# A change to a kernel

A Trainium2 kernel in raw Bass. Each change is traced through the code before it is run; then its result is given, and at the end why.

## The inputs

The reference program's inputs, by name, type and shape:

~~~text
x: float32 [8, 256, 256]
ctx_512: float32 [8, 1601, 64]
L0_xattn_Wq: float32 [2048, 256]
L0_xattn_w_kc_q: float32 [16, 128, 192]
L0_xattn_w_kc_kv: float32 [16, 128, 64]
L0_xattn_W_qr: float32 [16, 192, 64]
L0_xattn_W_kr: float32 [16, 64, 64]
L0_xattn_Wo: float32 [256, 2048]
L0_ffn_W_r: float32 [256, 1]
L0_ffn_b_r: float32 [1]
L0_ffn_W1: float32 [256, 1024]
L0_ffn_b1: float32 [1024]
L0_ffn_W2: float32 [1024, 256]
L0_ffn_b2: float32 [256]
L0_ffn_position_ids: int32 [4, 512]
L0_ffn_cache_position: int32 [512]
L1_xattn_Wq: float32 [256, 256]
L1_xattn_Wkv_expand: float32 [512, 64]
L1_xattn_Wout: float32 [256, 256]
L1_ffn_Wg: float32 [256, 8]
L1_ffn_W1: float32 [8, 256, 352]
L1_ffn_W3: float32 [8, 256, 352]
L1_ffn_W2: float32 [8, 352, 256]
L1_ffn_sw1: float32 [256, 352]
L1_ffn_sw3: float32 [256, 352]
L1_ffn_sw2: float32 [352, 256]
~~~

## The kernel

This version passes the check below. Parts that the changes do not touch are left out, as marked.

~~~python
from contextlib import ExitStack
import numpy as np
import concourse.bass as bass
from concourse import mybir
ALU = mybir.AluOpType
ACT = mybir.ActivationFunctionType
F32 = mybir.dt.float32
F16 = mybir.dt.float16
BF16 = mybir.dt.bfloat16
U32 = mybir.dt.uint32
AX = mybir.AxisListType
P = 128
BF_NP = mybir.dt.np(BF16)
B, S, D = 8, 256, 256
L = 1601
ST = S // P
NT = B * ST
DK = D // P
H0, K0, DC, DCQ, R0 = 16, 128, 64, 192, 64
LT = -(-L // P)
# ... lines 21 to 26 stand in the diff
SHIFT_ROWS = 16
SHIFT_MUL = 1.0 / (SHIFT_ONE * SHIFT_ROWS)
LN_1024 = float(np.log(1024.0))
LIVE = []
def new_semaphore(nc, name):
    LIVE.append(nc.alloc_semaphore(name))
    return LIVE[-1]
def clear_semaphores(nc):
    nc.all_engine_barrier()
    nc.clear_and_free_semaphores(list(LIVE))
# ... lines 37 to 45 left out
def rstd_refined(nc, link, rstd, root, agg, tmp):
# ... lines 47 to 49 left out
    link(nc.vector.scalar_tensor_tensor(out=tmp, in0=var, scalar=EPS, in1=tmp, op0=ALU.add, op1=ALU.mult))
    link(nc.vector.tensor_scalar(tmp, tmp, -0.5, 1.5, ALU.mult, ALU.add))
    link(nc.vector.tensor_tensor(rstd, rstd, tmp, ALU.mult))
def phase_weights(nc, ctx, t, keep):
    def sb(name, shape, dt=F32):
        return ctx.enter_context(nc.sbuf_tensor(name, shape, dt))
    def sem(name):
        return new_semaphore(nc, name)
    wqk = sb("a_wqk", [P, H0 * (D + DCQ)])
    wq = wqk[:, 0:H0 * D].rearrange("p (h d) -> p h d", h=H0)
    wkcq = wqk[:, H0 * D:H0 * (D + DCQ)].rearrange("p (h q) -> p h q", h=H0)
    w2p = wqk[:, 0:H0 * DK * DCQ].bitcast(F16).rearrange("p (h t q) -> p h t q", h=H0, t=2)
    wqr = sb("a_wqr", [HALF, H0, 2, R0])
# ... lines 63 to 66 left out
    w2 = sb("a_w2", [P, H0, DK * DCQ])
    rT = sb("a_rT", [R0, H0, DCQ + DC])
    m = sb("a_m", [HALF, H0, 2, DC])
    m2 = w2[0:HALF].rearrange("p h q -> p (h q)")[:, 0:H0 * 4 * DC].rearrange("p (h a b d) -> p h a b d",
# ... lines 71 to 73 left out
    rot = [sb(f"a_rot{i}", [P, LT, DC]) for i in range(2)]
    cosk = sb("a_cosk", [P, LT, DC])
    sink = sb("a_sink", [P, LT, DC])
    kv = keep["kv"]
    junk = sb("a_junk", [P, DK * DCQ])
# ... lines 79 to 105 left out
    in_t, kv_zeroed, rotated, kv_turned, roped = (sem("in_t"), sem("kv_zeroed"), sem("rotated"),
                                                  sem("kv_turned"), sem("roped"))
# ... lines 108 to 114 left out
    with nc.Block() as block:
        @block.sync
        def _(sp):
            for g in range(H0 // 4):
                heads = slice(4 * g, 4 * g + 4)
# ... lines 120 to 129 left out
            def load_context(b):
                sp.dma_start(kv[:, b, 0:LT - 1, :],
                             t["ctx_512"][b, 0:(LT - 1) * P, :].rearrange("(t p) d -> p t d", p=P)
                             ).then_inc(in_k[b], 16)
                sp.dma_start(kv[0:LLAST, b, LT - 1, :], t["ctx_512"][b, (LT - 1) * P:L, :]).then_inc(in_k[b], 16)
# ... lines 135 to 140 left out
            sp.dma_start(t["w2_scr"].rearrange("h p c -> p h c"),
                         wqk[:, 0:H0 * DK * DCQ].rearrange("p (h c) -> p h c", h=H0)).then_inc(stored, 16)
# ... lines 143 to 149 left out
        def _(pool):
            nc.gpsimd.memset(kv[:, :, LT - 1, :], 0.0).then_inc(kv_zeroed, 1)
            pool.wait_ge(in_t, 32)
            h = DC // 2
            for b in range(B):
                r = rot[b % 2]
                pool.wait_ge(in_k[b], 32)
                if b >= 2:
                    pool.wait_ge(roped, b - 1)
# ... lines 159 to 165 left out
                if b < POOL_SUMS:
                    nc.gpsimd.tensor_tensor(kv[:, b], kv[:, b], r[:], ALU.add).then_inc(roped, 1)
        @block.tensor
        def _(pe):
            for h in range(H0):
# ... lines 171 to 174 left out
                for c in range(DK):
                    mm = pe.matmul(psA[h % 4][:, c * DCQ:(c + 1) * DCQ], wq[:, h, c * P:(c + 1) * P],
# ... lines 177 to 182 left out
            for g in range(H0 // 2):
                n = A_RT + g
                pe.wait_ge(a_done, n - 3)
                for u in range(2):
                    h, o = 2 * g + u, u * (DCQ + DC)
                    for e in range(2):
                        pe.transpose(psA[n % 4][0:R0, o + e * HALF:o + (e + 1) * HALF], wqr[:, h, e, :],
                                     ident[0:HALF, 0:HALF])
                    mm = pe.transpose(psA[n % 4][0:R0, o + DCQ:o + DCQ + DC], wkr[:, h, :], ident[0:DC, 0:DC])
# ... lines 192 to 201 left out
            for g in range(N_M):
# ... lines 203 to 206 left out
                for u in range(2):
                    h = 2 * g + u
                    for e in range(2):
                        mm = pe.matmul(psD[n % 4][0:HALF, (2 * u + e) * DC:(2 * u + e + 1) * DC],
                                       rT[:, h, e * HALF:(e + 1) * HALF], rT[:, h, DCQ:DCQ + DC],
# ... lines 212 to 237 left out
        def _(act):
            act.dma_start(x[:], t["x"].rearrange("b (s p) d -> p (b s) d", p=P)).then_inc(in_x, 16)
            act.wait_ge(consts, 3)
            for h in range(H0):
# ... lines 242 to 244 left out
                nc.scalar.activation(junk[:], psA[h % 4][:, 0:DK * DCQ], ACT.Square,
                                     accum_out=norms[:, h:h + 1]).then_inc(norms_ready, 1)
                nc.scalar.activation(w2[:, h, :], psA[h % 4][:, 0:DK * DCQ], ACT.Copy).then_inc(a_done, 1)
# ... lines 248 to 263 left out
            for h in range(H0):
                act.wait_ge(norms_ready, H0 + h)
                nc.scalar.activation(junk[0:HALF, 0:2 * DC], m[:, h, :, :].rearrange("p e d -> p (e d)"),
                                     ACT.Square,
                                     accum_out=norms[0:HALF, H0 + h:H0 + h + 1]).then_inc(norms_ready, 1)
# ... lines 269 to 277 left out
        def _(dve):
# ... lines 279 to 292 left out
            for j in range(NT):
                nc.vector.tensor_scalar(x[:, j, :], x[:, j, :], agg[:, j, 0:1], rstd[:, j:j + 1],
                                        ALU.subtract, ALU.mult).then_inc(xln_ready, 1)
            dve.wait_ge(d_full, 1)
            nc.vector.tensor_scalar(nsum[:, 0:H0], psD[0][:, 0:H0], 1e-30, None, ALU.add).then_inc(d_done, 1)
# ... lines 298 to 303 left out
            def split(h):
                nc.vector.tensor_scalar(w2p[:, h, 0, :], w2[:, h, :], w_scale[:, h:h + 1], None,
                                        ALU.mult).then_inc(w2p_done, 1)
            def split_rest(h):
                dve.wait_ge(w2p_done, H0 + h)
                nc.vector.scalar_tensor_tensor(out=w2p[:, h, 1, :], in0=w2[:, h, :], scalar=w_scale[:, h:h + 1],
                                               in1=w2p[:, h, 0, :], op0=ALU.mult,
                                               op1=ALU.subtract).then_inc(w2p_done, 1)
            for h in range(H0):
                split(h)
            for g in range(N_M):
# ... lines 315 to 318 left out
                nc.vector.tensor_copy(m[:, 2 * g:2 * g + 2, :, :].rearrange("p h e d -> p (h e d)"),
                                      psD[n % 4][0:HALF, 0:4 * DC]).then_inc(d_done, 1)
# ... lines 321 to 330 left out
            link(nc.vector.tensor_scalar(bound[:], bound[:], 4.0 * D, 1e-30, ALU.mult, ALU.add))
# ... lines 332 to 337 left out
            for k in range(2):
                nc.vector.tensor_tensor(
                    m2[:, :, :, k, :], m[:],
                    m_scale[0:HALF, :].unsqueeze(2).unsqueeze(3).broadcast_to([HALF, H0, 2, DC]),
                    ALU.mult).then_inc(m2_ready, 1)
            for g in range(N_XT):
                n = D_XT + g
                dve.wait_ge(xh_done, g + 1)
                nc.vector.tensor_tensor(keep["xl"][:, :, 256 * g:256 * (g + 1)],
                                        psD[n % 4][:].rearrange("p (c s) -> p c s", c=DK),
                                        keep["xh"][:, :, 256 * g:256 * (g + 1)], ALU.subtract).then_inc(d_done, 1)
            for b in range(B):
                if b < POOL_SUMS:
                    dve.wait_ge(roped, b + 1)
                else:
                    dve.wait_ge(kv_turned, b + 1)
                    link(nc.vector.tensor_tensor(kv[:, b], kv[:, b], rot[b % 2][:], ALU.add))
                nc.vector.tensor_reduce(keep["amax"][:, b:b + 1], kv[:, b], AX.XY, ALU.max,
                                        apply_absolute_value=True).then_inc(amax_ready, 1)
            dve.wait_ge(amax_ready, B)
def phase_context(nc, ctx, t, keep):
    def sb(name, shape, dt=F32):
        return ctx.enter_context(nc.sbuf_tensor(name, shape, dt))
    def sem(name):
        return new_semaphore(nc, name)
# ... lines 363 to 367 left out
    ps = [ctx.enter_context(nc.psum_tensor(f"b_ps{i}", [P, 1024], F16)) for i in range(8)]
    in_ident, chain = sem("in_ident"), sem("b_chain")
    aall_ready = sem("aall_ready")
    v_ready, kt_full, k1_done, k2_done = sem("v_ready"), sem("kt_full"), sem("k1_done"), sem("k2_done")
    filled, high_copied = sem("b_filled"), sem("high_copied")
    V, KK1, KK2 = keep["V"], keep["KK1"], keep["KK2"]
    FIRST = 7
    jobs = [(b, lo, hi) for b in range(B) for lo, hi in ((0, FIRST), (FIRST, LT))]
    with nc.Block() as block:
        @block.sync
# ... lines 378 to 384 stand in the diff
        @block.gpsimd
        def _(pool):
            nc.gpsimd.partition_all_reduce(aall[:], amax[:], P, bass.bass_isa.ReduceOp.max
                                           ).then_inc(aall_ready, 1)
            pool.wait_ge(aall_ready, 1)
            nc.gpsimd.memset(KK2[0:2 * SHIFT_ROWS, :], SHIFT_ONE).then_inc(filled, 1)
            pool.wait_ge(filled, 1)
            nc.gpsimd.memset(KK2[2 * SHIFT_ROWS:DC, :], 0.0).then_inc(filled, 1)
            pool.wait_ge(filled, 2)
        @block.vector
        def _(dve):
# ... lines 396 to 400 left out
            def copy_high(b):
                dve.wait_ge(k1_done, 2 * b + 2)
                nc.vector.tensor_copy(KK2[DC:P, b * L:(b + 1) * L], KK1[DC:P, b * L:(b + 1) * L]
# ... lines 404 to 407 left out
            link(nc.vector.tensor_reduce(ktop[:], aall[:], AX.X, ALU.max))
            link(nc.vector.tensor_scalar(ktop[:], ktop[:], 1e-30, 1.0 / QK_TOP, ALU.add, ALU.mult))
# ... lines 410 to 413 left out
            for b in range(B):
                link(nc.vector.tensor_scalar(V[:, b, :, DC:2 * DC], kv[:, b], kscale[:, 0:1], None, ALU.mult))
                nc.vector.scalar_tensor_tensor(out=V[:, b, :, 0:DC], in0=kv[:, b], scalar=kscale[:, 0:1],
                                               in1=V[:, b, :, DC:2 * DC], op0=ALU.mult,
                                               op1=ALU.subtract).then_inc(v_ready, 1)
# ... lines 419 to 422 left out
        def _(pe):
            pe.wait_ge(in_ident, 16)
            for n, (b, lo, hi) in enumerate(jobs):
# ... lines 426 to 428 left out
                for i in range(lo, hi):
                    r = P if i < LT - 1 else LLAST
                    mm = pe.transpose(ps[n % 8][:, (i - lo) * P:(i - lo) * P + r], V[0:r, b, i, 0:2 * DC],
# ... lines 432 to 434 left out
        def _(act):
            act.dma_start(keep["ident16"][:], t["ident16"]).then_inc(in_ident, 16)
            for n, (b, lo, hi) in enumerate(jobs):
                w = min(hi * P, L) - lo * P
                act.wait_ge(kt_full, n + 1)
                if b % 2 == 0:
                    nc.scalar.activation(KK2[DC:P, b * L + lo * P:b * L + lo * P + w], ps[n % 8][DC:P, 0:w],
                                         ACT.Copy).then_inc(k2_done, 1)
                nc.scalar.activation(KK1[:, b * L + lo * P:b * L + lo * P + w], ps[n % 8][:, 0:w],
                                     ACT.Copy).then_inc(k1_done, 1)
def phase_attention0(nc, ctx, t, keep):
    def sb(name, shape, dt=F32):
        return ctx.enter_context(nc.sbuf_tensor(name, shape, dt))
    def sem(name):
        return new_semaphore(nc, name)
    HALF_L = 400
    TAIL = L - 3 * HALF_L
    AHEAD = 4
# ... lines 453 to 473 stand in the diff
    acc = [sb(f"c_acc{i}", [P, ST, W]) for i in range(2)]
    psS = [ctx.enter_context(nc.psum_tensor(f"c_psS{i}", [P, 1024], F32)) for i in range(2)]
# ... lines 476 to 481 stand in the diff
    qh_done, ql_done = sem("qh_done"), sem("ql_done")
# ... lines 483 to 508 stand in the diff
            queue.dma_start(part[:, c0:c1], whole[:, bass.ds(b * L + c0, c1 - c0)]).then_inc(in_kk[g], 16)
    def refill_values(queue, b, g):
        lo, hi = GROUPS[g]
        queue.dma_start(vb[:, lo:hi, :], V[:, bass.ds(b, 1), lo:hi, :].rearrange("p o t w -> p (o t) w")
                     ).then_inc(in_v[g], 16)
    with nc.Block() as block:
# ... lines 515 to 521 stand in the diff
                refill_maxima(sp, 0, half)
            for n in range(AHEAD - 1):
                sp.wait_ge(qb_full, n + 1)
                load_w2(n + 1)
                sp.wait_ge(qk_full, n + 1)
                load_m(n + 1)
            sp.sem_inc(sent[0], 16)
            sp.sem_inc(sent[1], 16)
            def step(n, u, b=None):
                if b is not None and u == 2:
# ... lines 532 to 552 left out
                sp.wait_ge(qk_full, n + 4)
# ... lines 554 to 572 left out
            for u in range(2):
                sp.wait_ge(sent[u], 16 + 16 * (H0 // 2))
            sp.dma_start(keep["wvo"], t["wvo_scr"]).then_inc(keep["in_wvo"], 16)
            sp.dma_start(keep["acc0"].rearrange("p h s w -> p h (s w)"),
                         t["acc_scr"][0:H0].rearrange("h p s w -> p h (s w)")).then_inc(keep["in_acc0"], 16)
            batch_steps(B - 1, 0)
            for u in range(2):
                sp.wait_ge(sent[u], 16 + 16 * (N // 2))
            sp.wait_ge(in_w2, 16 * (N + 4))
            for g in range(4):
# ... lines 583 to 589 stand in the diff
        def _(pe):
            def q_big(n, e, cs=tuple(range(DK))):
# ... lines 592 to 600 stand in the diff
            def q_lat(n):
                pe.wait_ge(rope_added, n + 1)
                pe.wait_ge(in_m, 16 * (n + 1))
                for e in range(2):
                    mm = pe.matmul(psQ[:, 0:S], ms[:, e, :], roped[:, e, :], start=(e == 0), stop=(e == 1))
                mm.then_inc(qk_full, 1)
            def maxima(n, k, slot):
                st, half = divmod(k, 2)
                if k == 0 and not (isinstance(n, int) and n == 0):
                    pe.wait_ge(shift_done, n)
# ... lines 611 to 618 stand in the diff
                    mm = pe.transpose(shiftT[:, st, :], mcol[:, st, :], ident16[:])
                mm.then_inc(shift_full, 1)
            def scores(n, g, slot, part=None):
                lo, hi = GROUPS[g]
                k0, k1 = part or (0, 2 * (hi - lo))
                if k0 == 0:
                    pe.wait_ge(exp_done, 4 * n + g + 1)
                for k in range(k0, k1):
                    one, i = divmod(k, hi - lo)
                    src, mov = ((kk1, q1), (kk2, q2))[one]
                    r = P if lo + i < LT - 1 else LLAST
                    mm = pe.matmul(psS[g % 2][0:r, i * S:(i + 1) * S],
                                   src[:, (lo + i) * P:(lo + i) * P + r], mov[slot][:, :],
                                   start=(one == 0 and i % 2 == 0), stop=(one == 1), skip_group_check=True)
                if k1 == 2 * (hi - lo):
                    mm.then_inc(s_full, 1)
            def values(n, g, part=None):
                lo, hi = GROUPS[g]
                t0, t1 = part or (0, hi - lo)
# ... lines 638 to 646 stand in the diff
                    for st in range(ST):
                        c0 = (i - lo) * S + st * P
                        pe.matmul(psV[:, st * W:(st + 1) * W], high[0:r, c0:c0 + P],
                                  vb[0:r, i, :],
                                  start=(i == 0 and st == 0), stop=False, skip_group_check=True)
                        mm = pe.matmul(psV[:, st * W + DC:(st + 1) * W], rest[g][0:r, c0:c0 + P],
                                       vb[0:r, i, DC:W],
                                       start=False, stop=(i == LT - 1), skip_group_check=True)
                if lo + t1 == hi:
# ... lines 656 to 661 stand in the diff
            for n in range(2):
# ... lines 663 to 669 stand in the diff
                q_big(n + 1, 1)
                for k in range(1, 4 - n):
                    maxima(n, k, n)
                if n == 0:
                    pe.wait_ge(mcol_done, 2)
                    shift(0)
                q_lat(n + 1)
            pe.wait_ge(shift_done, 1)
            for g in range(4):
                pe.wait_ge(in_kk[g], 32)
                pe.wait_ge(in_v[g], 16)
# ... lines 681 to 709 left out
        def _(act):
            def q_high(n, slot):
                act.wait_ge(qk_full, n + 1)
                nc.scalar.activation(q1[slot][:], psQ[:, 0:S], ACT.Copy).then_inc(qh_done, 1)
            def shift_copy(n, slot):
                act.wait_ge(shift_full, n + 1)
                nc.scalar.activation(q2[slot][0:DC, :].rearrange("p (s c) -> p s c", s=ST), shiftT, ACT.Copy).then_inc(shift_done, 1)
            def exp(n, g, slot):
                lo, hi = GROUPS[g]
                r = P if hi < LT else LLAST
                w = (hi - lo) * S
# ... lines 721 to 723 left out
                nc.scalar.activation(prob[g][0:r, 0:w], psS[g % 2][0:r, 0:w], ACT.Exp, bias=keep["ln1024"][0:r, :],
                                     scale=exp_scale[slot][0:r, :]).then_inc(exp_done, 1)
# ... lines 726 to 729 left out
            act.sem_inc(exp_done, 2)
# ... lines 731 to 736 left out
            with act.Fori(0, N // AHEAD) as j:
                for u in range(AHEAD):
# ... lines 739 to 743 left out
                    exp(n + 1, 0, (u + 1) % AHEAD)
                    q_high(n + 3, (u + 3) % AHEAD)
                    act.wait_ge(pv_done, 4 * n + 8)
                    act.wait_ge(sent[u % 2], 16 * (2 * j + u // 2) + 16)
                    nc.scalar.activation(acc[u % 2][:].rearrange("p s w -> p (s w)"), psV[:, 0:ST * W],
                                         ACT.Copy).then_inc(pv_drained, 1)
        @block.vector
        def _(dve):
            def rope(n):
# ... lines 753 to 763 stand in the diff
                nc.vector.tensor_tensor(q2[slot][DC:P, :], psQ[DC:P, 0:S], q1[slot][DC:P, :],
                                        ALU.subtract).then_inc(ql_done, 1)
# ... lines 766 to 772 stand in the diff
            def join(n, slot):
# ... lines 774 to 799 stand in the diff
            rope(0)
            q_low(0, 0)
            for n in range(2):
                reduce_max(n, 0)
                rope(n + 1)
                reduce_max(n, 1)
                reduce_max(n, 2)
                if n == 0:
# ... lines 808 to 849 stand in the diff
        return ctx.enter_context(nc.sbuf_tensor(name, shape, dt))
    def sem(name):
        return new_semaphore(nc, name)
    W = 2 * DC + 1
    G = H0 // 2
    wvo = keep["wvo"]
    ident = sb("d_ident", [P, P])
    acc = [keep["acc0"], sb("d_acc1", [P, H0, ST, W])]
    cs = [sb(f"d_cs{i}", [P, ST, H0, DC]) for i in range(2)]
    rec = sb("d_rec", [P, H0, ST])
# ... lines 860 to 867 left out
    with nc.Block() as block:
        @block.sync
        def _(sp):
            def load(b, u):
                sp.wait_ge(cs_read, b + 1)
                sp.dma_start(acc[u].rearrange("p h s w -> p h (s w)") if u == 0 else
                             acc[u][:].rearrange("p h s w -> p h (s w)"),
                             t["acc_scr"][bass.ds(b * H0, H0)].rearrange("h p s w -> p h (s w)")
# ... lines 876 to 881 left out
        def _(dve):
            def combine(b, u, j):
# ... lines 884 to 886 left out
                nc.vector.tensor_tensor(cs[u][:].rearrange("p s h d -> p h s d"), acc[u][:, :, :, 0:DC],
                                        acc[u][:, :, :, DC:2 * DC], ALU.add).then_inc(chain, 1)
# ... lines 889 to 893 left out
                nc.vector.tensor_tensor(cs[u][:].rearrange("p s h d -> p h s d"),
                                        cs[u][:].rearrange("p s h d -> p h s d"),
                                        rec[:].unsqueeze(3).broadcast_to([P, H0, ST, DC]),
# ... lines 897 to 899 left out
            def add_rows(b):
                for s in range(ST):
                    dve.wait_ge(o_full, 2 * b + s + 3)
                    xt = x[:, bass.ds(2 * b + s, 1), :].rearrange("p o d -> p (o d)")
                    nc.vector.tensor_tensor(xt, xt, psO[s][:, 0:D], ALU.add).then_inc(o_done, 1)
# ... lines 905 to 917 left out
        def _(pe):
# ... lines 919 to 922 left out
            with pe.Fori(0, B // 2) as j:
                for u in range(2):
                    b = 2 * j + u
                    pe.wait_ge(cs_ready, b + 1)
                    for s in range(ST):
                        for half in range(2):
                            pe.wait_ge(t_done, 4 * b + 2 * s + half + 1)
                            for g in range(4):
                                h = 2 * (4 * half + g)
                                mm = pe.transpose(psT[2 * s + half][:, g * P:(g + 1) * P],
                                                  cs[u][:, s, h:h + 2, :].rearrange("p h d -> p (h d)"), ident[:])
                            mm.then_inc(t_full, 1)
                    for s in range(ST):
# ... lines 936 to 942 left out
        def _(act):
# ... lines 944 to 946 left out
            with act.Fori(0, B // 2) as j:
                for u in range(2):
                    b = 2 * j + u
                    for s in range(ST):
                        for half in range(2):
                            act.wait_ge(t_full, 4 * b + 2 * s + half + 9)
                            if half == 0:
                                act.wait_ge(o_full, 2 * b + s + 1)
                            nc.scalar.activation(
                                cT[s][:, 4 * half:4 * half + 4, :].rearrange("p g c -> p (g c)"),
                                psT[2 * s + half][:], ACT.Copy).then_inc(t_done, 1)
class Norm:
    POOL_TILES = 3
    def __init__(self, nc, ctx, t, x, xn, xT, tag, banks):
        def sb(name, shape, dt=F32):
            return ctx.enter_context(nc.sbuf_tensor(tag + name, shape, dt))
        def sem(name):
            return new_semaphore(nc, tag + name)
# ... lines 965 to 982 left out
    def scale_rows(self, compute, j, signal):
        compute.tensor_scalar(self.xn[:, j, :], self.x[:, j, :], self.agg[:, j, 0:1], self.rstd[:, j:j + 1],
                              ALU.subtract, ALU.mult).then_inc(signal, 1)
# ... lines 986 to 1038 left out
def phase_ffn0(nc, ctx, t, x, xn, xT):
    def sb(name, shape, dt=F32):
        return ctx.enter_context(nc.sbuf_tensor("e_" + name, shape, dt))
    def sem(name):
        return new_semaphore(nc, "e_" + name)
# ... lines 1044 to 1054 left out
    rows = sb("rows", [P, NT * P])
# ... lines 1056 to 1060 left out
    slot = sb("slot", [P, NT])
# ... lines 1062 to 1079 left out
    with nc.Block() as block:
# ... lines 1081 to 1098 left out
        def _(dve):
# ... lines 1100 to 1111 left out
            for k in range(NB):
                dve.wait_ge(r_full, k + 1)
                nc.vector.tensor_scalar(rows[:, k * 512:(k + 1) * 512], ps[k][:], br[:, 0:1], None,
                                        ALU.add).then_inc(r_done, 1)
            dve.wait_ge(r_done, NB)
            link(nc.vector.tensor_tensor(diag[:], rows[:].rearrange("p (t q) -> p t q", t=NT),
                                         norm.ident[:].unsqueeze(1).broadcast_to([P, NT, P]), ALU.mult))
            link(nc.vector.tensor_reduce(wcol[:], diag[:], AX.X, ALU.add))
# ... lines 1120 to 1145 left out
            for k in range(SEL_T + 1):
                if k < SEL_T:
                    dve.wait_ge(y_full, k + 1)
                    nc.vector.tensor_tensor(y[:, k, :], ps[k][:, 0:D], b2[:], ALU.add).then_inc(y_done, 1)
                for j in range(max(k - 1, 0) * TPS, k * TPS):
                    dve.wait_ge(b_full, j + 1)
                    nc.vector.scalar_tensor_tensor(out=x[:, j, :], in0=ps[4 + j % 4][:, 0:D],
                                                   scalar=gate[:, j:j + 1], in1=x[:, j, :],
                                                   op0=ALU.mult, op1=ALU.add).then_inc(b_done, 1)
        @block.tensor
        def _(pe):
# ... lines 1157 to 1171 left out
            for b in range(B):
                pe.wait_ge(le_ready, ST * b + ST)
# ... lines 1174 to 1231 left out
NH = P // HD
# ... lines 1233 to 1235 left out
def phase_qkv1(nc, ctx, t, x, xn, xT, qT, kT, v, vm):
    def sb(name, shape, dt=F32):
        return ctx.enter_context(nc.sbuf_tensor("f_" + name, shape, dt))
    def sem(name):
        return new_semaphore(nc, "f_" + name)
# ... lines 1241 to 1347 left out
def phase_attention1(nc, ctx, t, x, qT, kT, v, vm):
    def sb(name, shape, dt=F32):
        return ctx.enter_context(nc.sbuf_tensor("g_" + name, shape, dt))
    def sem(name):
        return new_semaphore(nc, "g_" + name)
# ... lines 1353 to 1360 left out
    prob = [sb(f"prob{i}", [P, 1024]) for i in range(2)]
    pT = [sb(f"pT{i}", [P, 1024]) for i in range(2)]
    mx = [sb(f"mx{i}", [P, NH]) for i in range(2)]
# ... lines 1364 to 1369 left out
    psS = [ctx.enter_context(nc.psum_tensor(f"g_psS{i}", [P, 1024], F32)) for i in range(2)]
# ... lines 1371 to 1376 left out
    mx_done, bias_ready = sem("mx_done"), sem("bias_ready")
    exp_done = sem("exp_done")
# ... lines 1379 to 1392 left out
    with nc.Block() as block:
# ... lines 1394 to 1424 left out
        def _(pe):
            def scores(b_count, k, u):
                (h0, h1), w, st = heads(k)
                hh = k // 3
                slot = psS[k % 2]
# ... lines 1430 to 1442 left out
            def transposes(b, k):
                n = UNITS * b + k
                pe.wait_ge(exp_done, n + 2)
# ... lines 1446 to 1494 left out
            def batch(b, u, first=False):
                for k in range(UNITS):
                    pe.wait_ge(exp_done, UNITS * b + k + 1)
# ... lines 1498 to 1517 left out
        def _(act):
            def exps(b, k):
# ... lines 1520 to 1530 left out
                ins.then_inc(exp_done, 1)
# ... lines 1532 to 1536 left out
            act.sem_inc(exp_done, 1)
# ... lines 1538 to 1551 left out
        def _(dve):
            def maxima(b, k):
# ... lines 1554 to 1557 left out
                nc.vector.tensor_reduce(mx[k % 2][:, 0:nh], psS[k % 2][:].rearrange("p (h k) -> p h k", h=nh),
                                        AX.X, ALU.max).then_inc(mx_done, 1)
# ... lines 1560 to 1567 left out
            def reciprocals(b, hh):
                n = HH * b + hh
                dve.wait_ge(exp_done, UNITS * b + 3 * hh + 4)
                nc.vector.reciprocal(rec[:], sums[:, hh, :]).then_inc(r_chain, 1)
                dve.wait_ge(r_chain, n + 1)
                nc.vector.tensor_copy(recx[:].rearrange("p s h w -> p (s h) w"),
                                      rec[:].unsqueeze(2).broadcast_to([P, ST * NH, HD])).then_inc(r_ready, 1)
# ... lines 1575 to 1579 left out
            def add(b):
                dve.wait_ge(p_full, b + 1)
                rows = x[:, bass.ds(b * ST, ST), :]
                nc.vector.tensor_tensor(rows, rows, psX[:].rearrange("p (s d) -> p s d", s=ST),
                                        ALU.add).then_inc(p_done, 1)
            def queries(b, u):
                nc.vector.tensor_copy(q[u][:], qT[:, :, bass.ds(b * S, S)]).then_inc(q_ready, 1)
# ... lines 1587 to 1621 left out
def phase_moe(nc, ctx, t, x, xn, xT):
    def sb(name, shape, dt=F32):
        return ctx.enter_context(nc.sbuf_tensor("m_" + name, shape, dt))
    def sem(name):
        return new_semaphore(nc, "m_" + name)
# ... lines 1627 to 1657 left out
    slot = sb("slot", [P, NT])
# ... lines 1659 to 1662 left out
    psH = [ctx.enter_context(nc.psum_tensor(f"m_psH{i}", [P, 512], F32)) for i in range(4)]
# ... lines 1664 to 1667 left out
    zeroed, chain, const = sem("zeroed"), sem("chain"), sem("const")
# ... lines 1669 to 1686 left out
    with nc.Block() as block:
        @block.sync
        def _(sp):
# ... lines 1690 to 1696 left out
            sp.wait_ge(zeroed, 1)
# ... lines 1698 to 1732 left out
        def _(pool):
            nc.gpsimd.memset(zero[:], 0.0).then_inc(zeroed, 1)
# ... lines 1735 to 1745 left out
            for j in range(NT):
                nc.gpsimd.indirect_dma_start(
                    out=back[:, j, :], out_offset=None, in_=t["oe_scr"],
                    in_offset=bass.IndirectOffsetOnAxis(ap=g_idx[:, j:j + 1], axis=0),
# ... lines 1750 to 1752 left out
        def _(pe):
            def hidden(n, a1, a3, moving, part):
                for f in ((0,), (1, 2))[part]:
                    f0, fw = FT1[f]
                    slot = psH[f]
                    pe.wait_ge(g_done, FTN * n + f + 1)
                    for k, a in enumerate((a1, a3)):
                        for c in range(DK):
                            mm = pe.matmul(slot[0:fw, k * CAP1:(k + 1) * CAP1], a[:, c, f0:f0 + fw],
                                           moving(c), start=(c == 0), stop=(c == DK - 1))
                    mm.then_inc(h_full, 1)
            def down(n, a2, u):
                for r in range(2):
# ... lines 1766 to 1768 left out
                    for f, (_, fw) in enumerate(FT1):
# ... lines 1770 to 1781 left out
            def shared(n, i, last):
                moving = (lambda c: xT[:, c, i * CAP1:(i + 1) * CAP1] if isinstance(i, int) else
                          xT[:, c, bass.ds(i * CAP1, CAP1)])
# ... lines 1785 to 1807 left out
            for j in range(NT - 1):
                left = NT - 1 - j
                mm = pe.matmul(psR[:, (j + 1) * E1:w], onesb[:],
                               ohb[:, j:j + 1, :].broadcast_to([P, left, E1]),
# ... lines 1812 to 1828 left out
        def _(act):
# ... lines 1830 to 1862 left out
            for k, (n, _) in enumerate(TAILS):
# ... lines 1864 to 1868 left out
        def _(dve):
# ... lines 1870 to 1880 left out
            def add_shared(n, i):
                for r in range(2):
                    dve.wait_ge(y_full, 2 * n + r + 1)
                    row = x[:, bass.ds(2 * i + r, 1), :].rearrange("p o d -> p (o d)")
                    nc.vector.tensor_tensor(row, row, psY[r][:, 0:D], ALU.add).then_inc(y_done, 1)
# ... lines 1886 to 1893 left out
            link(nc.vector.tensor_reduce(top[:], logit[:], AX.X, ALU.max))
            nc.vector.tensor_tensor(ex[:], logit[:], top[:].unsqueeze(2).broadcast_to([P, NT, E1]),
                                    ALU.subtract).then_inc(l_done, 1)
            dve.wait_ge(ex_ready, 1)
            link(nc.vector.tensor_reduce(tot[:], ex[:], AX.X, ALU.add))
            link(nc.vector.tensor_reduce(top[:], ex[:], AX.X, ALU.max))
            link(nc.vector.tensor_tensor(val[:], ex[:], top[:].unsqueeze(2).broadcast_to([P, NT, E1]), ALU.is_ge))
            link(nc.vector.tensor_tensor(val[:], val[:], rank[:].unsqueeze(1).broadcast_to([P, NT, E1]), ALU.mult))
            link(nc.vector.tensor_reduce(pos[:], val[:], AX.X, ALU.max))
            link(nc.vector.tensor_tensor(oh[:], val[:], pos[:].unsqueeze(2).broadcast_to([P, NT, E1]),
# ... lines 1904 to 1907 left out
            link(nc.vector.tensor_tensor(val[:], oh[:], ebase[:].unsqueeze(1).broadcast_to([P, NT, E1]), ALU.mult))
            link(nc.vector.tensor_reduce(ebs[:], val[:], AX.X, ALU.add))
# ... lines 1910 to 1916 left out
            link(nc.vector.tensor_reduce(pos[:], cum[:], AX.X, ALU.add))
            link(nc.vector.tensor_scalar(keepm[:], pos[:], CAP1 + 0.5, None, ALU.is_lt))
            link(nc.vector.scalar_tensor_tensor(out=slot[:], in0=pos[:], scalar=-1.0, in1=ebs[:],
                                                op0=ALU.add, op1=ALU.add))
            link(nc.vector.tensor_tensor(slot[:], slot[:], keepm[:], ALU.mult))
            link(nc.vector.tensor_copy(g_idx[:], slot[:]))
            link(nc.vector.tensor_tensor(gate[:], gate[:], keepm[:], ALU.mult))
            link(nc.vector.tensor_scalar(keepm[:], keepm[:], -OUT_OF_RANGE, OUT_OF_RANGE, ALU.mult, ALU.add))
            link(nc.vector.tensor_tensor(slot[:], slot[:], keepm[:], ALU.add))
            nc.vector.tensor_copy(s_idx[:], slot[:]).then_inc(idx_ready, 1)
# ... lines 1927 to 1936 left out
            def add_own(j0, j1):
                for j in range(j0, j1):
                    nc.vector.scalar_tensor_tensor(out=x[:, j, :], in0=back[:, j, :], scalar=gate[:, j:j + 1],
                                                   in1=x[:, j, :], op0=ALU.mult, op1=ALU.add).then_inc(x_final, 1)
            for k, (n, i) in enumerate(TAILS):
# ... lines 1942 to 1951 left out
SCRATCH = {
    "w2_scr": (H0, P, DK * DCQ),
    "m_scr": (H0, HALF, 4 * DC),
    "wvo_scr": (P, H0 // 2, D),
    "acc_scr": (B * H0, P, ST, 2 * DC + 1),
# ... lines 1957 to 1959 left out
def tables():
# ... lines 1961 to 1964 left out
        return (np.repeat(np.sin(f), 2, axis=1).astype(np.float32),
                np.repeat(np.cos(f), 2, axis=1).astype(np.float32))
    sin_q, cos_q = rope(S, DCQ)
    sin_k, cos_k = rope(L, DC)
    sq, cq = sin_q.T, cos_q.T
    tabs = {
        "tabA": np.concatenate([cq[:HALF], cq[HALF:]], axis=1),
        "tabB": np.concatenate([sq[HALF:], -sq[:HALF]], axis=1),
    }
    sgn = np.concatenate([-sin_k[:, :DC // 2], sin_k[:, DC // 2:]], axis=1)
    for name, tab in (("cosk", cos_k), ("sink", sgn)):
        full = np.zeros((LT * P, DC), np.float32)
        full[:L] = tab
        tabs[name] = full.reshape(LT, P, DC).transpose(1, 0, 2)
    tabs["ident"] = np.eye(P, dtype=np.float32)
    tabs["upper"] = np.triu(np.ones((P, P), np.float32)).astype(BF_NP)
    tabs["iota"] = np.broadcast_to(np.arange(P, dtype=np.float32), (P, P))
    first = np.repeat(np.arange(B, dtype=np.float32) % 2 * CAP - 1.0, ST)
    tabs["cap_base"] = np.broadcast_to(first, (P, NT))
# ... lines 1984 to 1986 left out
    tabs["rank"] = np.broadcast_to(np.arange(E1, 0, -1, dtype=np.float32), (P, E1))
    tabs["ebase"] = np.broadcast_to(np.arange(E1, dtype=np.float32) * CAP1, (P, E1))
    tabs["ident16"] = np.eye(P, dtype=np.float16)
    return {k: np.ascontiguousarray(v) for k, v in tabs.items()}
def build(nc, t):
    LIVE.clear()
    with ExitStack() as whole:
        def sb(ctx, name, shape, dt=F32):
            return ctx.enter_context(nc.sbuf_tensor(name, shape, dt))
        k_unscale = sb(whole, "k_unscale", [P, 1])
        kv = sb(whole, "kv", [P, B * LT * DC])[:]
        n_acc = H0 * ST * (2 * DC + 1)
        acc0 = kv[:, 0:n_acc].rearrange("p (h s w) -> p h s w", h=H0, s=ST)
        wvo = kv[:, n_acc:n_acc + H0 // 2 * D].rearrange("p (g d) -> p g d", g=H0 // 2)
        layer0 = whole.enter_context(ExitStack())
        keep = {
            "qscale": sb(layer0, "qscale", [P, H0]),
            "qk_scale": sb(layer0, "qk_scale", [P, H0]),
# ... lines 2005 to 2009 left out
            **{name: new_semaphore(nc, name) for name in ("in_tab", "in_w2", "in_m", "in_xb")},
            "amax": sb(layer0, "amax", [P, B]),
            "ln1024": sb(layer0, "ln1024", [P, 1]),
            "ident16": sb(layer0, "ident16_sb", [P, P], F16),
            "kv": kv.rearrange("p (b t d) -> p b t d", b=B, t=LT),
            "xh": sb(layer0, "xh", [P, DK, B * S], F16),
            "xl": sb(layer0, "xl", [P, DK, B * S], F16),
        }
        with ExitStack() as ctx:
# ... lines 2019 to 2025 stand in the diff
        keep["KK1"] = sb(layer0, "KK1", [P, B * L], F16)
        keep["KK2"] = sb(layer0, "KK2", [P, B * L], F16)
        with ExitStack() as ctx:
            phase_context(nc, ctx, t, keep)
        with ExitStack() as ctx:
            phase_attention0(nc, ctx, t, keep)
        layer0.close()
        x = sb(whole, "x_rows", [P, NT, D])
        xn = sb(whole, "xn_rows", [P, NT, D])
        xT = sb(whole, "xT_rows", [P, DK, B * S])
# ... lines 2036 to 2040 left out
        with ExitStack() as layer1:
# ... lines 2042 to 2044 left out
            vm = [sb(layer1, f"vm{i}", [P, ST * HH, NH * VROW]) for i in range(2)]
# ... lines 2046 to 2072 left out
~~~

## The check

Each version is built for the chip and then run in the instruction-level simulator with its race detector on. The run must end, and the outputs must be finite and agree with the reference within bounds. A version can fail by a data race, a semaphore race, a deadlock, NaN or inf, wrong values, a read of memory that it has not written, or a refusal by the build. The simulator fills memory that was never written with NaN and refuses most reads of bytes that still belong to an earlier tile. The race detector takes semaphore waits and drains, with what follows from them, as order. Queue order serves between TensorE's matmuls and transposes, except in the row-tile case below; on another engine it does not order a compute instruction's write after an earlier compute instruction's read, whatever the distance. It also counts as data races, when nothing orders them, two engines on one PSUM bank and 32-partition quadrant, reads included; two matmuls from different row tiles of one tiling mode into one bank and quadrant; and two Pool instructions in which different Q7 cores both read or both write the same 16 partitions, the cores being counted from each operand's start partition. A wait on an engine's compute instruction covers its earlier compute instructions. Most reads of SBUF or PSUM bytes last written under another tensor's name are refused, padding included.

## Change 1, to the kernel above

~~~diff
--- before.py
+++ after.py
@@ -21,6 +21,7 @@
 LLAST = L - (LT - 1) * P
 HALF = DCQ // 2
 EPS = 1e-5
+W2_PAD = 16
 QK_TOP = 2.0 ** 14
 W_TOP = 2.0 ** 12
 SHIFT_ONE = 2.0 ** 15
@@ -378,7 +379,7 @@
         def _(sp):
             for i, part in enumerate((keep["xh"], keep["xl"])):
                 sp.dma_start(keep["xb"][:, i], part[:, :, 0:S]).then_inc(keep["in_xb"], 16)
-            sp.dma_start(keep["w2s"][:], t["w2_scr"][0]).then_inc(keep["in_w2"], 16)
+            sp.dma_start(keep["w2s"][:, 0:DK * DCQ], t["w2_scr"][0]).then_inc(keep["in_w2"], 16)
             sp.dma_start(keep["ms"][:], t["m_scr"][0].rearrange("p (a b) -> p a b", a=2)).then_inc(keep["in_m"], 16)
             sp.dma_start(keep["tabA"][:], t["tabA"]).then_inc(keep["in_tab"], 16)
             sp.dma_start(keep["tabB"][:], t["tabB"]).then_inc(keep["in_tab"], 16)
@@ -453,21 +454,18 @@
     V, KK1, KK2, xh, xl = keep["V"], keep["KK1"], keep["KK2"], keep["xh"], keep["xl"]
     kk1 = sb("c_kk1", [P, L], F16)
     kk2 = sb("c_kk2", [P, L], F16)
-    kkm = [sb(f"c_kkm{i}", [P, 2 * TAIL], F16) for i in range(2)]
+    kkm = [sb(f"c_kkm{i}", [P, TAIL], F16) for i in range(2)]
     vb = sb("c_vb", [P, LT, 2 * DC + 1], F16)
     ident16 = keep["ident16"]
     tabA, tabB, w2s, ms, xb = (keep[name] for name in ("tabA", "tabB", "w2s", "ms", "xb"))
     in_tab, in_w2, in_m, in_xb = (keep[name] for name in ("in_tab", "in_w2", "in_m", "in_xb"))
-    w2p = w2s[:].bitcast(F16).rearrange("p (t c) -> p t c", t=2)
-    ropeA = sb("c_ropeA", [HALF, 2, S])
+    w2p = w2s[:].bitcast(F16)
     ropeB = sb("c_ropeB", [HALF, 2, S])
     roped = sb("c_roped", [HALF, 2, S])
     q1 = [sb(f"c_q1_{i}", [P, S], F16) for i in range(AHEAD)]
     q2 = [sb(f"c_q2_{i}", [P, S], F16) for i in range(AHEAD)]
     prob = [sb(f"c_prob{i}", [P, 4 * S if i < 3 else S]) for i in range(4)]
     rest = [sb(f"c_rest{i}", [P, 4 * S if i < 3 else S], F16) for i in range(4)]
-    mxp = sb("c_mxp", [P, ST, 2])
-    mx = sb("c_mx", [P, ST])
     mcol = sb("c_mcol", [P, ST, DC], F16)
     exp_scale = [sb(f"c_exp_scale{i}", [P, 1]) for i in range(AHEAD)]
     W = 2 * DC + 1
@@ -476,6 +474,8 @@
     psM = ctx.enter_context(nc.psum_tensor("c_psM", [P, 2, 512], F32))
     psQ = ctx.enter_context(nc.psum_tensor("c_psQ", [P, 512], F32))
     psV = ctx.enter_context(nc.psum_tensor("c_psV", [P, 512], F32))
+    mxp = psM[:, 0, HALF_L + DC + 4:HALF_L + DC + 4 + 2 * ST].rearrange("p (s h) -> p s h", s=ST)
+    mx = psM[:, 0, HALF_L + DC + 4 + 2 * ST:HALF_L + DC + 4 + 3 * ST]
     shiftT = psM[0:DC, :, HALF_L:HALF_L + DC].bitcast(F16)
     qb_full, rope_done, qk_full = sem("qb_full"), sem("rope_done"), sem("qk_full")
     rope_added = sem("rope_added")
@@ -483,26 +483,26 @@
     mx_full, mx_done, mx_joined, mcol_done = sem("mx_full"), sem("mx_done"), sem("mx_joined"), sem("mcol_done")
     shift_full, shift_done = sem("shift_full"), sem("shift_done")
     s_full, exp_done = sem("s_full"), sem("exp_done")
-    rest_dve, rest_pool = sem("rest_dve"), sem("rest_pool")
+    rest_done = sem("rest_done")
     pv_done = sem("pv_done")
     pv_drained = sem("pv_drained")
     sent = [sem(f"sent{i}") for i in range(2)]
-    zeroed = sem("c_zeroed")
+    zeroed, pad_zeroed = sem("c_zeroed"), sem("pad_zeroed")
     in_kk = [sem(f"in_kk{g}") for g in range(4)]
     in_v = [sem(f"in_v{g}") for g in range(4)]
     in_kkm = [sem(f"in_kkm{i}") for i in range(2)]
     N = B * H0
     GROUPS = [(0, 4), (4, 8), (8, 12), (12, 13)]
     CHUNKS = [((0, HALF_L), (HALF_L, HALF_L)), ((L - 2 * TAIL, TAIL), (L - TAIL, TAIL))]
-    POOL_COLS = 704
     def head(n):
         return n % H0
     def refill_x(queue, b):
         for i, part in enumerate((xh, xl)):
             queue.dma_start(xb[:, i], part[:, :, bass.ds(b * S, S)]).then_inc(in_xb, 16)
     def refill_maxima(queue, b, half):
-        c0, w = CHUNKS[half][0][0], 2 * CHUNKS[half][0][1]
-        queue.dma_start(kkm[half][:, 0:w], KK1[:, bass.ds(b * L + c0, w)]).then_inc(in_kkm[half], 16)
+        for i, (c0, w) in enumerate(CHUNKS[half]):
+            queue.dma_start(kkm[half][i * DC:(i + 1) * DC, 0:w],
+                            KK1[DC:P, bass.ds(b * L + c0, w)]).then_inc(in_kkm[half], 16)
     def refill_scores(queue, b, g):
         c0, c1 = GROUPS[g][0] * P, min(GROUPS[g][1] * P, L)
         for part, whole in ((kk1, KK1), (kk2, KK2)):
@@ -515,7 +515,7 @@
         @block.sync
         def _(sp):
             def load_w2(n):
-                sp.dma_start(w2s[:], t["w2_scr"][head(n)]).then_inc(in_w2, 16)
+                sp.dma_start(w2s[:, 0:DK * DCQ], t["w2_scr"][head(n)]).then_inc(in_w2, 16)
             def load_m(n):
                 sp.dma_start(ms[:], t["m_scr"][head(n)].rearrange("p (a b) -> p a b", a=2)).then_inc(in_m, 16)
             for half in range(2):
@@ -583,7 +583,7 @@
                 sp.wait_ge(in_kk[g], 32 * (B + 1))
                 sp.wait_ge(in_v[g], 16 * (B + 1))
             for half in range(2):
-                sp.wait_ge(in_kkm[half], 16 * (B + 1))
+                sp.wait_ge(in_kkm[half], 32 * (B + 1))
             sp.wait_ge(in_xb, 32 * (B + 1))
             sp.wait_ge(in_m, 16 * (N + 4))
         @block.tensor
@@ -592,9 +592,10 @@
                 if e == 0 and cs[0] == 0:
                     pe.wait_ge(in_w2, 16 * (n + 1))
                 for c in cs:
-                    cols = slice(c * DCQ + e * HALF, c * DCQ + (e + 1) * HALF)
+                    c0 = c * DCQ + e * HALF
                     for i, (w, x) in enumerate(((0, 0), (0, 1), (1, 0))):
-                        mm = pe.matmul(psQ[0:HALF, e * S:(e + 1) * S], w2p[:, w, cols], xb[:, x, c, :],
+                        mm = pe.matmul(psQ[:, e * S:(e + 1) * S],
+                                       w2p[:, w * DK * DCQ + c0:w * DK * DCQ + c0 + P], xb[:, x, c, :],
                                        start=(c == 0 and i == 0), stop=(c == DK - 1 and i == 2))
                 if e == 1 and cs[-1] == DK - 1:
                     mm.then_inc(qb_full, 1)
@@ -611,8 +612,9 @@
                 if not (isinstance(n, int) and n == 0 and k == 0):
                     pe.wait_ge(mx_done, 4 * n + k)
                 for i, (c0, w) in enumerate(CHUNKS[half]):
-                    mm = pe.matmul(psM[:, i, 0:w], q1[slot][:, st * P:(st + 1) * P],
-                                   kkm[half][:, i * w:(i + 1) * w], start=True, stop=True)
+                    rows = slice(i * DC, (i + 1) * DC)
+                    mm = pe.matmul(psM[:, i, 0:w], q1[slot][rows, st * P:(st + 1) * P],
+                                   kkm[half][rows, 0:w], start=True, stop=True)
                 mm.then_inc(mx_full, 1)
             def shift(n):
                 for st in range(ST):
@@ -638,9 +640,7 @@
                 if g == 0:
                     pe.wait_ge(pv_drained, n + 1)
                 if t0 == 0:
-                    if g < 3:
-                        pe.wait_ge(rest_pool, 3 * n + g + 1)
-                    pe.wait_ge(rest_dve, 4 * n + g + 1)
+                    pe.wait_ge(rest_done, 4 * n + g + 1)
                 high = prob[g][:].bitcast(BF16).rearrange("p (c t) -> p c t", t=2)[:, :, 1]
                 for i in range(lo + t0, lo + t1):
                     r = P if i < LT - 1 else LLAST
@@ -656,6 +656,7 @@
                     mm.then_inc(pv_done, 1)
             pe.sem_inc(pv_done, 4)
             pe.wait_ge(in_xb, 32)
+            pe.wait_ge(pad_zeroed, 1)
             q_big(0, 0)
             q_big(0, 1)
             q_lat(0)
@@ -663,7 +664,7 @@
                 pe.wait_ge(qh_done, n + 1)
                 if n == 0:
                     for i in range(2):
-                        pe.wait_ge(in_kkm[i], 16)
+                        pe.wait_ge(in_kkm[i], 32)
                 maxima(n, 0, n)
                 pe.wait_ge(ql_done, n + 1)
                 q_big(n + 1, 0)
@@ -753,11 +754,14 @@
                 dve.wait_ge(qb_full, n + 1)
                 if not isinstance(n, int) or n > 0:
                     dve.wait_ge(qk_full, n)
-                nc.vector.tensor_tensor(ropeA[:].rearrange("p e s -> p (e s)"), psQ[0:HALF, :], tabA[:],
-                                        ALU.mult).then_inc(rope_done, 1)
                 for e in range(2):
                     nc.vector.tensor_tensor(ropeB[:, 1 - e, :], psQ[0:HALF, e * S:(e + 1) * S],
                                             tabB[:, e * S:(e + 1) * S], ALU.mult).then_inc(rope_done, 1)
+                dve.wait_ge(rope_done, 3 * n + 2)
+                nc.vector.tensor_tensor(psQ[0:HALF, :], psQ[0:HALF, :], tabA[:], ALU.mult).then_inc(rope_done, 1)
+                dve.wait_ge(rope_done, 3 * n + 3)
+                nc.vector.tensor_tensor(roped[:].rearrange("p e s -> p (e s)"), psQ[0:HALF, :],
+                                        ropeB[:].rearrange("p e s -> p (e s)"), ALU.add).then_inc(rope_added, 1)
             def q_low(n, slot):
                 dve.wait_ge(qh_done, n + 1)
                 dve.wait_ge(in_xb, 32 * ((n + 1) // H0) + 32)
@@ -766,7 +770,7 @@
             def reduce_max(n, k):
                 st, half = divmod(k, 2)
                 dve.wait_ge(mx_full, 4 * n + k + 1)
-                dve.wait_ge(in_kkm[(k + 1) % 2], 16 * ((n + (k + 1) // 4) // H0) + 16)
+                dve.wait_ge(in_kkm[(k + 1) % 2], 32 * ((n + (k + 1) // 4) // H0) + 32)
                 w = CHUNKS[half][0][1]
                 nc.vector.tensor_reduce(mxp[:, st, half:half + 1], psM[:, :, 0:w], AX.XY,
                                         ALU.max).then_inc(mx_done, 1)
@@ -774,26 +778,18 @@
                 dve.wait_ge(mx_done, 4 * n + 4)
                 nc.vector.tensor_scalar(exp_scale[slot][:], keep["qk_scale"][:, bass.ds(head(n), 1)], 1.0, None,
                                         ALU.mult).then_inc(mx_joined, 1)
-                nc.vector.tensor_reduce(mx[:], mxp[:], AX.X, ALU.max).then_inc(mx_joined, 1)
+                nc.vector.tensor_reduce(mx, mxp, AX.X, ALU.max).then_inc(mx_joined, 1)
                 dve.wait_ge(mx_joined, 2 * n + 2)
                 if not isinstance(n, int) or n > 0:
                     dve.wait_ge(shift_full, n)
-                m = mx[:].unsqueeze(2).broadcast_to([P, ST, SHIFT_ROWS])
+                m = mx.unsqueeze(2).broadcast_to([P, ST, SHIFT_ROWS])
                 nc.vector.tensor_scalar(mcol[:, :, 0:SHIFT_ROWS], m, -SHIFT_MUL, None,
                                         ALU.mult).then_inc(mcol_done, 1)
                 dve.wait_ge(mcol_done, 2 * n + 1)
                 nc.vector.scalar_tensor_tensor(out=mcol[:, :, SHIFT_ROWS:2 * SHIFT_ROWS], in0=m,
                                                scalar=-SHIFT_MUL, in1=mcol[:, :, 0:SHIFT_ROWS],
                                                op0=ALU.mult, op1=ALU.subtract).then_inc(mcol_done, 1)
-            def rest_of(n, g):
-                lo, hi = GROUPS[g]
-                r = P if hi < LT else LLAST
-                c0, c1 = (POOL_COLS if g < 3 else 0), (hi - lo) * S
-                dve.wait_ge(exp_done, 4 * n + g + 3)
-                dve.wait_ge(in_v[g], 16 * (n // H0) + 16)
-                high = prob[g][:].bitcast(BF16).rearrange("p (c t) -> p c t", t=2)[:, :, 1]
-                nc.vector.tensor_tensor(rest[g][0:r, c0:c1], prob[g][0:r, c0:c1], high[0:r, c0:c1],
-                                        ALU.subtract).then_inc(rest_dve, 1)
+            nc.vector.memset(w2s[:, DK * DCQ:], 0.0).then_inc(pad_zeroed, 1)
             nc.vector.memset(mcol[:], 0.0).then_inc(zeroed, 1)
             dve.wait_ge(zeroed, 1)
             dve.wait_ge(in_tab, 32)
@@ -808,42 +804,32 @@
                     reduce_max(0, 3)
                     join(0, 0)
                 q_low(n + 1, n + 1)
-            rest_of(0, 0)
             with dve.Fori(0, N // AHEAD) as j:
                 for u in range(AHEAD):
                     n = AHEAD * j + u
                     reduce_max(n + 1, 3)
                     join(n + 1, (u + 1) % AHEAD)
-                    rest_of(n, 1)
-                    rest_of(n, 2)
                     rope(n + 3)
-                    reduce_max(n + 2, 0)
-                    rest_of(n, 3)
-                    reduce_max(n + 2, 1)
-                    rest_of(n + 1, 0)
-                    reduce_max(n + 2, 2)
+                    for k in range(3):
+                        reduce_max(n + 2, k)
                     q_low(n + 3, (u + 3) % AHEAD)
         @block.gpsimd
         def _(pool):
-            def rope_sum(n):
-                pool.wait_ge(rope_done, 3 * n + 3)
-                if not isinstance(n, int) or n > 0:
-                    pool.wait_ge(qk_full, n)
-                nc.gpsimd.tensor_tensor(roped[:], ropeA[:], ropeB[:], ALU.add).then_inc(rope_added, 1)
             def rest_of(n, g):
+                lo, hi = GROUPS[g]
+                r, w = P if hi < LT else LLAST, (hi - lo) * S
                 pool.wait_ge(exp_done, 4 * n + g + 3)
+                pool.wait_ge(in_v[g], 16 * (n // H0) + 16)
                 high = prob[g][:].bitcast(BF16).rearrange("p (c t) -> p c t", t=2)[:, :, 1]
-                nc.gpsimd.tensor_tensor(rest[g][:, 0:POOL_COLS], prob[g][:, 0:POOL_COLS],
-                                        high[:, 0:POOL_COLS], ALU.subtract).then_inc(rest_pool, 1)
-            for n in range(3):
-                rope_sum(n)
+                nc.gpsimd.tensor_tensor(rest[g][0:r, 0:w], prob[g][0:r, 0:w], high[0:r, 0:w],
+                                        ALU.subtract).then_inc(rest_done, 1)
             rest_of(0, 0)
             with pool.Fori(0, N // AHEAD) as j:
                 for u in range(AHEAD):
                     n = AHEAD * j + u
                     rest_of(n, 1)
                     rest_of(n, 2)
-                    rope_sum(n + 3)
+                    rest_of(n, 3)
                     rest_of(n + 1, 0)
 def phase_project0(nc, ctx, t, keep, x):
     def sb(name, shape, dt=F32):
@@ -2019,7 +2005,7 @@
             phase_weights(nc, ctx, t, keep)
         keep["tabA"] = sb(layer0, "c_tabA", [HALF, 2 * S])
         keep["tabB"] = sb(layer0, "c_tabB", [HALF, 2 * S])
-        keep["w2s"] = sb(layer0, "c_w2s", [P, DK * DCQ])
+        keep["w2s"] = sb(layer0, "c_w2s", [P, DK * DCQ + W2_PAD])
         keep["ms"] = sb(layer0, "c_ms", [HALF, 2, P])
         keep["xb"] = sb(layer0, "c_xb", [P, 2, DK, S], F16)
         keep["V"] = sb(layer0, "V", [P, B, LT, 2 * DC + 1], F16)
~~~

### Trace

**1. Hunks in order.**
- `W2_PAD = 16`; `w2s` becomes `[P, 400]` fp32.
- The first `w2s` load and `load_w2` write `w2s[:, 0:384]`.
- `kkm[i]` becomes `[P, 401]` F16; `w2p` is a flat F16 view; `ropeA` and the SBUF `mxp`, `mx` are removed.
- `mxp`, `mx` become views of `psM[:, 0, ...]`.
- `rest_dve`, `rest_pool` merge into `rest_done`; `pad_zeroed` is new.
- `refill_maxima` issues two DMAs from `KK1[DC:P]`; `in_kkm` waits go from 16 to 32.
- `q_big` uses 128 weight columns and writes `psQ[:, ...]`.
- `maxima` uses rows 0:64 and 64:128.
- `values` waits on `rest_done`; PE waits on `pad_zeroed`.
- `rope` multiplies `psQ` in place and adds on DVE.
- `join` reads `mx`, `mxp` from PSUM.
- `rest_of` moves to Pool; DVE memsets the pad; `rope_sum` is removed.

**2. Pad of `w2s`.** `w2p` has 800 F16 columns. The last slice has `w=1, c=1, e=1`: 384+192+96 = 672, ending at 800, in bounds. Columns 768:800 are the pad, written by `memset(w2s[:, DK * DCQ:], 0.0).then_inc(pad_zeroed, 1)`, and `pe.wait_ge(pad_zeroed, 1)` precedes `q_big(0, 0)`. The loads stop at fp32 column 384. Rows 96:128 of `psQ` receive finite products that `rope` does not read. `q_lat` then overwrites `psQ[:, 0:S]` with `start=(e == 0)`.

**3. `kkm` refill.** TAIL = 401. Half 0 takes keys 0:400 and 400:800; half 1 takes 799:1200 and 1200:1601. Each lands on partitions `i*64:(i+1)*64`, and the matmul reads the same `0:w`. Two DMAs give 32 per refill, matching PE's 32, the final `32 * (B + 1)`, and DVE's `32 * (...) + 32`. The sync waits between refills are left out (lines 532 to 572).

**4. Row-tiled `maxima`.** Both operands start at partition `i*64`, so the row positions agree. The outputs `psM[:, 0]` and `psM[:, 1]` are different banks. The next call waits on `mx_done >= 4n+k`, which follows the reduce of both banks. `shift` transposes with 128 rows, another tiling mode.

What do the two halves multiply? The transpose of `V[..., 0:2*DC]` puts the low key part on `KK1[0:64]` and the high part on `KK1[64:128]`. `q_low` uses only `psQ[DC:P]` against `KK2[DC:P]` (high keys), and `scores` multiplies `q1` rows 0:64 by the low keys. That split works only if both halves of `psQ` hold the same query, consistent with `m2[:, :, :, k, :]` written twice from `m`. The new maximum is q_high·k_high, short of the low-key term. The shift cancels in normalisation, and the error is about 2^-11 relative.

**5. `rope` counts.** For n=0 the two `ropeB` writes give `rope_done` 1 and 2, and the wait at 2 orders the in-place write after both reads. The multiply gives 3, and the wait at 3 orders the add. For n=5 the waits are 17 and 18. Each instruction has one PSUM tensor input and a 4-byte output. `roped` is rewritten after `dve.wait_ge(qk_full, n)`. Are `ropeB` writes of n+1 ordered after the add of n? `rope(n+1)` waits `qk_full >= n+1`; `q_lat(n)` waited `rope_added >= n+1`, so the chain closes it. `q_lat(n)` overwrites `psQ` only after the add.

**6. `rest_of` on Pool.** All operands are SBUF and start at partition 0. The order is (0,0), (0,1), (0,2), (0,3), (1,0), so `rest_done` reaches 4n+g+1 at (n,g), as PE waits. Consecutive instructions touch different `prob[g]` and `rest[g]`. The last trip runs `rest_of(128, 0)` with `in_v[0] >= 144 = 16 * (B + 1)`, a value the sync queue also expects. The removed DVE waits on `exp_done` and `in_v` move to Pool; the removed `rope_sum` waits are covered in step 5.

**7. Layout of bank 0 of `psM`.** Maxima use fp32 columns 0:401, `shiftT` uses 400:464 in both banks, `mxp` uses 468:472, `mx` uses 472:474. The bytes of `mxp` and `mx` are separate, but the bank is shared by three engines. The Trainium skill, "PSUM — Partial Sum Buffer", states that two engines on one bank and quadrant collide even at disjoint columns.

**8. `reduce_max` against PE.** The reduce already reads both banks after `mx_full >= 4n+k+1`, and its write to `mxp` is part of the same instruction. PE's next `maxima` waits `mx_done`. Closed by `pe.wait_ge(mx_done, 4 * n + k)`.

**9. `join` against PE and ACT.** `join(n)` touches bank 0 three times: the reduce (`mx_joined`), then two reads of `m` (`mcol_done` 2n+1 and 2n+2). None of them raises `mx_done`. In the prologue PE runs `pe.wait_ge(mcol_done, 2)` before `shift(0)`, so that shift follows `join(0)`. ACT's `shift_copy(0)` follows `shift_full >= 1`. `maxima(1, 0)` waits `shift_done >= 1`, which follows `shift_copy(0)`, `shift(0)` and `join(0)`. In general `maxima(n, 0)` waits `shift_done >= n`, so it follows `join(n-1)`, provided the loop's shift waits on `mcol_done` as it must for `mcol`. Those lines (681 to 709) are left out.

In the other direction, `join(n)` waits `mx_done >= 4n+4`, which follows `maxima(n, 3)`, which follows `maxima(n, 0)` and so `shift_copy(n-1)`. The next PE write to bank 0 is `shift(n)`, behind `mcol_done`. PE and ACT accesses are all ordered around `join`.

**10. DVE against itself on `mxp` and `mx`.** `reduce_max(n+2, 0)` writes `mxp[:, 0, 0]` after `join(n+1)` read it. It waits `mx_full`, which follows `maxima(n+2, 0)` and `shift_done >= n+2`, and therefore `join(n+1)`. The write of `mx` in `join(n+1)` follows the reads of `join(n)` by the same chain. All four `mxp` entries are written before `mx_done` reaches 4n+4. A `start=True` matmul clears bits only, so the data survives. Reads of `mx` take one PSUM tensor input, with `mcol` in SBUF.

**11. `psQ` handoff.** `q_big(n+1, 0)` in the prologue follows `pe.wait_ge(ql_done, n + 1)`, which covers `q_low` and, through `qh_done`, ACT's copy. The wider write stays in the same bank, whose readers are finished by then.

**12. Deadlock by the new DVE order.** DVE now does `rope(n+3)`, then `reduce_max(n+2, 0..2)`, then `q_low(n+3)`, the same relative order as before with the `rest_of` calls taken out. Pool waits only on `exp_done` and `in_v`. The dropped DVE wait on `in_v` removes a dependency from DVE. Whether the sync refill of `vb` relied on it: PE's `values` now gets `in_v[g]` through `rest_done`, which Pool raises after that wait.

**13. Weighing.** No step reaches a failure. The riskiest new access is `join` reading and writing `mx` in bank 0 of `psM`, closed by PE's `mcol_done` wait before `shift` (printed for the prologue only), `pe.wait_ge(shift_done, n)` in `maxima` and `dve.wait_ge(mx_done, 4 * n + 4)` in `join`. Next are the row-tiled `maxima`, kept apart by bank, and the two-DMA `in_kkm` counts. The PE loop and the sync refill waits are not printed. The forecast is a pass, with a data race on PSUM as the likeliest alternative.

Verdict before the run: it passes the check (chance of passing: 66 in 100).

### Result

The version passed the check.

## Why change 1 passed

A near version failed with a data race:

~~~text
PsumBankConflict: PSUM bank conflict (core 0): PE WRITE(c_psV) and the earlier DVE WRITE(c_psV) both use PSUM bank 7, partitions 0-31, and nothing orders them: the earlier instruction is DVE instruction #192 and engine PE is only synchronized with DVE instructions through #191.
Prior Instruction I-2565 : DVE TensorReduce wait:S[in_kkm1]>=32 out=[dt.float32@c_psV_set+266:[[512, 128], [1, 1]]] in=[dt.float32@c_psM_set:[[1024, 128], [512, 2], [1, 400]]] op=AluOpType.max axis=AxisListType.XY  update:S[mx_done]++1
[cut]
~~~

From that version to this one:

~~~diff
--- before.py
+++ after.py
@@ -475,6 +475,6 @@
     psQ = ctx.enter_context(nc.psum_tensor("c_psQ", [P, 512], F32))
     psV = ctx.enter_context(nc.psum_tensor("c_psV", [P, 512], F32))
-    mxp = psV[:, 2 * W + 6:2 * W + 6 + 2 * ST].rearrange("p (s h) -> p s h", s=ST)
-    mx = psV[:, 2 * W + 6 + 2 * ST:2 * W + 6 + 3 * ST]
+    mxp = psM[:, 0, HALF_L + DC + 4:HALF_L + DC + 4 + 2 * ST].rearrange("p (s h) -> p s h", s=ST)
+    mx = psM[:, 0, HALF_L + DC + 4 + 2 * ST:HALF_L + DC + 4 + 3 * ST]
     shiftT = psM[0:DC, :, HALF_L:HALF_L + DC].bitcast(F16)
     qb_full, rope_done, qk_full = sem("qb_full"), sem("rope_done"), sem("qk_full")
~~~

The most exposed edit is the move of `mxp` and `mx` into PSUM. The Trainium skill, "PSUM — Partial Sum Buffer", states that two engines on one bank and quadrant collide even at disjoint columns; the check counts this as a race.

The near version put `mxp` in `psV` at `2 * W + 6` = 264. Its message names a DVE `TensorReduce` writing `c_psV_set+266` (that is `mxp[:, 1, 0]`), reading 400 columns in each of the two banks of `c_psM` and raising `mx_done`: `reduce_max` with st=1, half=0. The PE write to `c_psV` is likely a matmul of `values`, whose printed waits (`pv_drained`, `rest_done`) do not follow that reduce. PE was synchronized only through DVE #191, one short of #192.

This version puts the views in `psM[:, 0, ...]`, columns 468:474. `reduce_max` already reads that bank, so `pe.wait_ge(mx_done, 4 * n + k)` in `maxima` covers its write too. `join` starts behind `dve.wait_ge(mx_done, 4 * n + 4)`. `shift(0)` follows `pe.wait_ge(mcol_done, 2)`, and the next `maxima(n, 0)` follows `pe.wait_ge(shift_done, n)`. In the passing original both tiles were in SBUF, so neither added an access to a PSUM bank. The loop's wait before `shift` is not printed; the chip is not run.

The trace in hindsight. Steps 8 and 9 decided it: `mx_done` covers the reduce's write to `mxp`, and the `mcol_done`, `shift_done` and `mx_done` waits fence `join`. Steps 9 and 10 rested on the left-out PE loop (a `mcol_done` wait before `shift`). Steps 3 and 12 rested on the left-out sync refill waits. Step 11 traced the `psQ` handoff for the prologue only. Step 4 inferred that both halves of `psQ` hold the same query. The pass settles these for the simulator: no race was reported and the values were within bounds.

To carry over. When a small scratch tile moves into spare columns of a PSUM bank, list every other engine that touches that bank in the scratch's 32-partition quadrants and check that each instruction reading or writing the scratch is ordered by a wait against those accesses; between two engines disjoint columns do not count. A bank whose TensorE writes already wait on that same instruction's semaphore needs no new wait to order those writes after that instruction; the other engines and the other scratch accesses still have to be checked.
